# A change to a kernel

A Trainium2 kernel in raw Bass. Each change is traced through the code before it is run; then its result is given, and at the end why.

## The inputs

From the reference program:

~~~python
kernel_name = 'mk_seq_postln_d1_jaxref_r4_2083a7'
~~~

The reference program's inputs, by name, type and shape:

~~~text
L0_attn_x: float32 [8, 1024, 256]
L0_attn_ln_g: float32 [256]
L0_attn_ln_b: float32 [256]
L0_attn_w_qkv: float32 [768, 256]
L0_attn_b_qkv: float32 [768]
L0_attn_w_ent: float32 [1, 256]
L0_attn_b_ent: float32 [1]
L0_attn_w_out: float32 [256, 256]
L0_attn_b_out: float32 [256]
L0_ffn_w_gate: float32 [704, 256]
L0_ffn_w_up: float32 [704, 256]
L0_ffn_w_down: float32 [256, 704]
~~~

## The kernel

This version passes the check below. Parts that the changes do not touch are left out, as marked.

~~~python
from contextlib import ExitStack
import concourse.bass as bass
from concourse import mybir
F32 = mybir.dt.float32
BF16 = mybir.dt.bfloat16
I32 = mybir.dt.int32
ALU = mybir.AluOpType
ACT = mybir.ActivationFunctionType
X = mybir.AxisListType.X
P = 128
B, S, H = 8, 1024, 256
NH, HD = 16, 16
I = 704
BLOCK = 16
TOK = B * S
QUAD = 512
TT = QUAD // P
NQ = TOK // QUAD
KH = H // P
GH = 4
NG = NH // GH
KT = S // P
NB = I // BLOCK
IT = (I + P - 1) // P
IREST = I - (IT - 1) * P
HALF = I // 2
EXP_SCALE = HD ** -0.5 / 0.1
OUT_SCALE = 0.1
MASKED = -1e30
RMAGIC = 0x5F3759DF
C_ROUND = float(2 ** 22 + 4)
MIDS = ((5.0, 1), (3.5, 2), (2.5, 1), (1.75, 2), (1.25, 1), (0.75, 1), (0.25, 1))
Q_PARTS = (0, 0, 1, 1, 0, 2)
K_PARTS = (0, 1, 0, 1, 2, 0)
ROWS = HD * len(Q_PARTS)
MROWS = 3
RING = 4
def steps_of_group():
    out = []
    for qc in range(2):
        for kt in range(TT * (qc + 1)):
            first = max(QUAD * qc, P * kt)
            out.append((qc, kt, first, QUAD * (qc + 1) - first))
    return out
def chunks_of_head():
    out = []
    for qt in range(KT):
        n = P * (qt + 1)
        for k0 in range(0, n, QUAD):
            out.append((qt, k0, min(QUAD, n - k0)))
# ... lines 51 to 57 stand in the diff
    qk_d = nc.dram_tensor("qk_parts", [B * NG, 2, 3, GH * HD, S], BF16, kind="Internal").ap()
    v_d = nc.dram_tensor("v_padded", [B * NG, P, KT, GH * 32], F32, kind="Internal").ap()
    ctx = ExitStack()
    with ctx:
        def sb(name, shape, dt=F32, c=ctx):
            return c.enter_context(nc.sbuf_tensor(name, shape, dt))
        def sem(name, c=ctx):
            return c.enter_context(nc.semaphore(name))
        ident = sb("ident", [P, P])
        identb = sb("identb", [P, P], BF16)
        future = sb("future", [P, P], BF16)
        attn = sb("attn", [P, TOK // P, H])
        wgT = sb("wgT", [P, KH, I])
        wuT = sb("wuT", [P, KH, I])
        wdT = sb("wdT", [P, IT, H])
        phases = (constants, project, attention, weights, feed_forward)
        env = dict(locals())
        constants(nc, env)
        project(nc, env)
        attention(nc, env)
        weights(nc, env)
        feed_forward(nc, env)
def wait_apart(eng, sem, value, fence):
    eng.wait_ge(sem, value)
    if not isinstance(value, int):
        eng.sem_inc(fence, 1)
def before_last(n):
    return 0 if isinstance(n, int) and n == 0 else n - 1
class Chain:
    def __init__(self, eng, sem, base=0):
        self.eng, self.sem, self.base, self.n = eng, sem, base, 0
    def link(self, ins, fence=None):
        self.n += 1
        ins.then_inc(self.sem, 1)
        if fence:
            wait_apart(self.eng, self.sem, self.base + self.n, fence)
        else:
            self.eng.wait_ge(self.sem, self.base + self.n)
def inverse_root(dve, chain, var, eps, work, r):
    v, a, bits = work
    chain.link(dve.tensor_scalar(v, var, eps, None, ALU.add))
    chain.link(dve.tensor_single_scalar(bits, v.bitcast(I32), 1, ALU.logical_shift_right))
    chain.link(dve.tensor_scalar(r.bitcast(I32), bits, -1.0, float(RMAGIC), ALU.mult, ALU.add))
    for _ in range(3):
        chain.link(dve.tensor_tensor(a, r, r, ALU.mult))
        chain.link(dve.scalar_tensor_tensor(out=a, in0=a, scalar=-0.5, in1=v, op0=ALU.mult, op1=ALU.mult))
        chain.link(dve.scalar_tensor_tensor(out=r, in0=a, scalar=1.5, in1=r, op0=ALU.add, op1=ALU.mult))
ROOT_LINKS = 3 + 3 * 3
def constants(nc, env):
    ident, identb, future = env["ident"], env["identb"], env["future"]
    with nc.semaphore("const_step") as const_step, nc.Block() as block:
        @block.gpsimd
        def _(pool):
            ch = Chain(pool, const_step)
            ch.link(pool.memset(ident[:], 0.0))
            ch.link(pool.memset(future[:], 0.0))
            ch.link(pool.affine_select(out=ident[:], in_=ident[:], compare_op=ALU.not_equal, fill=1.0, base=0,
                                       pattern=[[-1, P]], channel_multiplier=1))
            ch.link(pool.affine_select(out=future[:], in_=future[:], compare_op=ALU.is_ge, fill=MASKED, base=0,
                                       pattern=[[-1, P]], channel_multiplier=1))
            ch.link(pool.tensor_copy(identb[:], ident[:]))
def project(nc, env):
    x_q, qk_d, v_d = env["x_q"], env["qk_d"], env["v_d"]
    ident = env["ident"]
    FT = 2 * NH * HD // P
    with ExitStack() as c:
        def sb(name, shape, dt=F32):
            return c.enter_context(nc.sbuf_tensor(name, shape, dt))
        def sem(name):
            return c.enter_context(nc.semaphore(name))
        def pair(name):
            return [sem(f"{name}_{u}") for u in range(2)]
# ... lines 130 to 138 left out
        mv = sb("mv", [P, TT, 2])
# ... lines 140 to 148 left out
        ps = [c.enter_context(nc.psum_tensor(f"ps{k}", [P, QUAD], F32)) for k in range(8)]
        T_BANK, QK_BANK, V_BANK = 0, 2, 6
# ... lines 151 to 154 left out
        step = sem("step")
# ... lines 156 to 173 left out
        with nc.Block() as block:
            @block.sync
            def _(sp):
                for dst, src in ((wqk[:], env["w_qkT"].rearrange("(k p) n -> p k n", p=P)),
# ... lines 178 to 181 left out
                    sp.dma_start(dst, src).then_inc(w_in, 16)
                def load(n, i, u):
                    sp.wait_ge(xn_ready, TT * n - TT)
                    sp.dma_start(xin[:, u], x_q[bass.ds(n, 1)].rearrange("o p t h -> (o p) t h")).then_inc(x_in[u], 16)
                for u in range(2):
                    sp.dma_start(xin[:, u], x_q[u]).then_inc(x_in[u], 16)
                def stores(i):
                    for u in range(2):
                        n = 2 * i + u
                        for ft in range(FT):
                            sp.wait_ge(part3, FT * n + ft + 1)
# ... lines 193 to 198 left out
                        sp.wait_ge(v_gated, TT * (n + 1))
# ... lines 200 to 204 left out
                with sp.Fori(0, NQ // 2 - 1) as i:
                    for u in range(2):
                        sp.wait_ge(xn_ready, TT * (2 * i + u + 1))
# ... lines 208 to 211 left out
                for u in range(2):
                    sp.wait_ge(qk_out[u], 16 * QK_DMAS * NQ // 2)
                    sp.wait_ge(v_out[u], 16 * V_DMAS * NQ // 2)
            @block.vector
            def _(dve):
                links = TT + TT + ROOT_LINKS
                fence = sem("dve_fence1")
                for u in range(2):
                    dve.memset(vp[:, u, :, :, HD:HD + 1], 1.0).then_inc(filled, 1)
                    dve.memset(vp[:, u, :, :, HD + 1:], 0.0).then_inc(filled, 1)
                dve.wait_ge(w_in, 16 * 7)
                dve.wait_ge(filled, 4)
                def norm(n, i, u):
# ... lines 225 to 232 left out
                    dve.scalar_tensor_tensor(out=nmr[:, u], in0=mv[:, :, 0], scalar=-1.0, in1=rstd[:, u],
                                             op0=ALU.mult, op1=ALU.mult).then_inc(norm_ready, 1)
                    dve.wait_ge(norm_ready, n + 1)
                    assert ch.n == links
                def split(n, i, u):
                    for ft in range(FT):
                        dve.wait_ge(part1, FT * n + ft + 1)
                        if ft >= 2:
                            dve.wait_ge(part3, FT * n + ft - 1)
                        else:
                            dve.wait_ge(part3, FT * n)
                        dve.scalar_tensor_tensor(out=rest[:, ft % 2], in0=ps[QK_BANK + ft][:], scalar=bqk[:, ft:ft + 1],
                                                 in1=parts[:, u, ft, 0], op0=ALU.add, op1=ALU.subtract
                                                 ).then_inc(rest_ready, 1)
                    dve.wait_ge(v_out[u], 16 * V_DMAS * i)
                    for t in range(TT):
                        dve.wait_ge(v_ps, TT * n + t + 1)
                        dve.tensor_tensor(vp[:, u, t, :, 0:HD],
                                          ps[V_BANK + t % 2][:, 0:H].rearrange("p (h d) -> p h d", d=HD),
                                          bv[:].rearrange("p (h d) -> p h d", d=HD), ALU.add).then_inc(v_ready, 1)
                    dve.wait_ge(g_ready, TT * (n + 1))
                    ch = Chain(dve, gate_step, 2 * n)
                    ch.link(dve.tensor_scalar(gate[:, u], gate[:, u], 1.0, None, ALU.add))
                    ch.link(dve.reciprocal(gate[:, u], gate[:, u]))
                    dve.tensor_scalar(gate[:, u], gate[:, u], 0.1, 2.0, ALU.max, ALU.min).then_inc(gate_ready, 1)
# ... lines 258 to 266 left out
            def _(pool):
                fence = sem("pool_fence1")
                def norm(n, i, u):
                    pool.wait_ge(xT_ps, KH * before_last(n))
                    wait_apart(pool, norm_ready, n + 1, fence)
                    for t in range(TT):
                        pool.tensor_scalar(xn[:, u, t], xin[:, u, t], rstd[:, u, t:t + 1], nmr[:, u, t:t + 1],
                                           ALU.mult, ALU.add).then_inc(xn_ready, 1)
                def split(n, i, u):
                    for ft in range(FT):
                        wait_apart(pool, rest_ready, FT * n + ft + 1, fence)
                        pool.tensor_scalar(parts[:, u, ft, 1], rest[:, ft % 2], 1.0, 0.0, ALU.mult, ALU.add
                                           ).then_inc(part2, 1)
                        pool.wait_ge(part2, FT * n + ft + 1)
                        pool.tensor_tensor(parts[:, u, ft, 2], rest[:, ft % 2], parts[:, u, ft, 1], ALU.subtract
                                           ).then_inc(part3, 1)
# ... lines 283 to 288 left out
                for u in range(2):
                    split(NQ - 2 + u, NQ // 2 - 1, u)
            @block.scalar
            def _(act):
# ... lines 293 to 295 left out
                def turn(n, i, u):
                    for f in range(KH):
# ... lines 298 to 300 left out
                        act.activation(xnT[:, u, f], ps[T_BANK + f][:], ACT.Identity, bias=lnb[:, f:f + 1],
                                       scale=lng[:, f:f + 1]).then_inc(xT_ready, 1)
                def split(n, i, u):
                    act.wait_ge(qk_out[u], 16 * QK_DMAS * i)
                    for ft in range(FT):
                        act.wait_ge(qk_ps, FT * n + ft + 1)
                        act.activation(parts[:, u, ft, 0], ps[QK_BANK + ft][:], ACT.Identity, bias=bqk[:, ft:ft + 1]
                                       ).then_inc(part1, 1)
                    for t in range(TT):
                        act.wait_ge(v_ready, TT * n + t + 1)
                        act.activation(gate[:, u, t:t + 1], ps[V_BANK + t % 2][:, H:H + 1], ACT.Exp,
                                       bias=nbe[:], scale=-1.0).then_inc(g_ready, 1)
                    act.wait_ge(gate_ready, n + 1)
                    for t in range(TT):
                        v = vp[:, u, t, :, 0:HD]
                        act.activation(v, v, ACT.Copy, scale=gate[:, u, t:t + 1]).then_inc(v_gated, 1)
                turn(0, 0, 0)
                with act.Fori(0, NQ // 2 - 1) as i:
                    for u in range(2):
                        turn(2 * i + u + 1, i + u, 1 - u)
                        split(2 * i + u, i, u)
                turn(NQ - 1, NQ // 2 - 1, 1)
                for u in range(2):
                    split(NQ - 2 + u, NQ // 2 - 1, u)
            @block.tensor
            def _(pe):
                pe.wait_ge(w_in, 16 * 7)
                def turn(n, u):
                    pe.wait_ge(xT_ready, KH * n)
                    for f in range(KH):
                        for t in range(TT):
                            if f == 0:
                                pe.wait_ge(xn_ready, TT * n + t + 1)
                            mm = pe.transpose(ps[T_BANK + f][:, t * P:(t + 1) * P], xn[:, u, t, f * P:(f + 1) * P],
                                              ident[:])
                        mm.then_inc(xT_ps, 1)
                def products(n, u):
                    pe.wait_ge(xT_ready, KH * (n + 1))
                    for ft in range(FT):
                        pe.wait_ge(rest_ready, FT * n)
                        for k in range(KH):
                            mm = pe.matmul(ps[QK_BANK + ft][:], wqk[:, k, ft * P:(ft + 1) * P], xnT[:, u, k],
                                           start=(k == 0), stop=(k == KH - 1))
                        mm.then_inc(qk_ps, 1)
                    for t in range(TT):
                        pe.wait_ge(g_ready, TT * n if t < 2 else TT * n + t - 1)
                        for k in range(KH):
                            mm = pe.matmul(ps[V_BANK + t % 2][:, 0:H + 1], xnT[:, u, k, t * P:(t + 1) * P], wve[:, k],
                                           start=(k == 0), stop=(k == KH - 1))
                        mm.then_inc(v_ps, 1)
                turn(0, 0)
                with pe.Fori(0, NQ // 2 - 1) as i:
                    for u in range(2):
                        turn(2 * i + u + 1, 1 - u)
                        products(2 * i + u, u)
                turn(NQ - 1, 1)
                for u in range(2):
                    products(NQ - 2 + u, u)
# ... lines 359 to 367 stand in the diff
        def sem(name):
            return c.enter_context(nc.semaphore(name))
        qp = sb("qp", [P, NG, GH, S], BF16)
        kp = sb("kp", [P, NG, GH, S], BF16)
        vg = sb("vg", [P, NG, KT, GH * 32])
        pt = sb("pt", [P, RING, GH, QUAD])
        mxc = sb("mxc", [P, 2, GH, NCH])
# ... lines 375 to 385 stand in the diff
        qk_in = [sem(f"qk_in{g}") for g in range(NG)]
        v_in = [sem(f"v_in{g}") for g in range(NG)]
# ... lines 388 to 418 stand in the diff
                sp.wait_ge(ones, NG)
                for g in range(NG):
# ... lines 421 to 600 stand in the diff
    with ExitStack() as c:
        def sb(name, shape, dt=F32):
            return c.enter_context(nc.sbuf_tensor(name, shape, dt))
        def sem(name):
            return c.enter_context(nc.semaphore(name))
        W = IT * H
        raw = sb("raw", [P, 3, W])
        mag = sb("mag", [P, W])
        over = sb("over", [P, W], BF16)
        acc = sb("acc", [P, W], BF16)
        mid = sb("mid", [P, W // BLOCK])
        scale = sb("scale", [P, 3, W // BLOCK])
        ps = [c.enter_context(nc.psum_tensor(f"wps{k}", [P, QUAD], F32)) for k in range(8)]
        raw_in = sem("raw_in")
        padded = sem("padded")
        step = sem("step3")
        fp4_ready = sem("fp4_ready")
        turned = sem("turned")
        copied = sem("copied")
        widths = (IT * H, IT * H, KH * I)
        def moves():
            out = []
            for m, dst in ((0, wgT), (1, wuT)):
                for k in range(KH):
                    for n0 in (0, TT):
                        n1 = min(n0 + TT, IT)
                        out.append((m, [(n * H + k * P, P, P if n < IT - 1 else IREST) for n in range(n0, n1)],
                                    dst[:, k, n0 * P:min(n1 * P, I)], P))
            for t in range(IT):
                w = P if t < IT - 1 else IREST
                out.append((2, [(n * I + t * P, w, P) for n in range(KH)], wdT[0:w, t, :], w))
            return out
        MOVES = moves()
        with nc.Block() as block:
            @block.sync
            def _(sp):
                sp.wait_ge(padded, 2)
                for m, w in ((0, env["w_gate"]), (1, env["w_up"])):
                    v = raw[:, m].rearrange("p (n h) -> p n h", h=H)
                    sp.dma_start(v[:, 0:IT - 1], w[0:(IT - 1) * P].rearrange("(n p) h -> p n h", p=P)).then_inc(raw_in, 16)
                    sp.dma_start(v[0:IREST, IT - 1], w[(IT - 1) * P:I]).then_inc(raw_in, 16)
                sp.dma_start(raw[:, 2, 0:KH * I].rearrange("p (n i) -> p n i", i=I),
                             env["w_down"].rearrange("(n p) i -> p n i", p=P)).then_inc(raw_in, 16)
            @block.gpsimd
            def _(pool):
# ... lines 646 to 648 left out
            def _(dve):
                dve.wait_ge(raw_in, 16 * 5)
                dve.wait_ge(padded, 2)
                ch = Chain(dve, step)
                for m in range(3):
                    w, n = widths[m], widths[m] // BLOCK
                    wide = lambda v: v.rearrange("p (n o) -> p n o", o=1).to_broadcast([P, n, BLOCK])
                    src, a, s, o = (v.rearrange("p (n b) -> p n b", b=BLOCK)
                                    for v in (raw[:, m, 0:w], mag[:, 0:w], acc[:, 0:w], over[:, 0:w]))
                    sc, mi = scale[:, m, 0:n], mid[:, 0:n]
                    ch.link(dve.tensor_reduce(sc, src, X, ALU.max, apply_absolute_value=True))
                    ch.link(dve.tensor_scalar(sc, sc, 1.0 / 6.0, 1e-12, ALU.mult, ALU.max))
                    ch.link(dve.tensor_single_scalar(mag[:, 0:w].bitcast(I32), raw[:, m, 0:w].bitcast(I32), 0x7FFFFFFF,
                                                     ALU.bitwise_and))
                    for k, (middle, times) in enumerate(MIDS):
                        ch.link(dve.tensor_scalar(mi, sc, middle, None, ALU.mult))
                        ch.link(dve.tensor_tensor(s if k == 0 else o, a, wide(mi), ALU.is_gt))
                        if k and times == 1:
                            ch.link(dve.tensor_tensor(s, s, o, ALU.add))
                        elif k:
                            ch.link(dve.scalar_tensor_tensor(out=s, in0=s, scalar=float(times), in1=o, op0=ALU.mult,
# ... lines 670 to 672 left out
                    dve.tensor_tensor(src, a, wide(sc), ALU.mult).then_inc(fp4_ready, 1)
                    dve.wait_ge(fp4_ready, m + 1)
            @block.tensor
            def _(pe):
                for k, (m, srcs, dst, rows) in enumerate(MOVES):
# ... lines 678 to 680 left out
                    at = 0
                    for col, w, n in srcs:
                        mm = pe.transpose(ps[k % 8][0:w, at:at + n], raw[0:n, m, col:col + w], ident[0:n, 0:n])
                        at += n
                    mm.then_inc(turned, 1)
            @block.scalar
            def _(act):
                for k, (m, srcs, dst, rows) in enumerate(MOVES):
                    act.wait_ge(turned, k + 1)
                    act.activation(dst, ps[k % 8][0:rows, 0:sum(n for _, _, n in srcs)], ACT.Copy).then_inc(copied, 1)
def feed_forward(nc, env):
    x_q, out_q = env["x_q"], env["out_q"]
    attn, ident, wgT, wuT, wdT = (env[k] for k in ("attn", "ident", "wgT", "wuT", "wdT"))
    PADI = IT * P
    with ExitStack() as c:
        def sb(name, shape, dt=F32):
            return c.enter_context(nc.sbuf_tensor(name, shape, dt))
        def sem(name):
            return c.enter_context(nc.semaphore(name))
        def pair(name):
            return [sem(f"{name}_{u}") for u in range(2)]
# ... lines 702 to 707 left out
        mv = sb("fmv", [P, TT, 2])
# ... lines 709 to 728 left out
        psum = c.enter_context(nc.psum_tensor("psum3", [P, 8, QUAD], F32))
        GATE, UP, TURN, MIX = 0, 2, 4, 6
# ... lines 731 to 733 left out
        step = sem("fstep")
# ... lines 735 to 755 left out
        def run(eng, body):
            body(-2, 0)
            body(-1, 1)
            with eng.Fori(0, NQ // 2 - 1) as i:
                for u in range(2):
                    body(2 * i + u, u)
            body(NQ - 2, 0)
            body(NQ - 1, 1)
# ... lines 764 to 767 left out
        with nc.Block() as block:
            @block.sync
            def _(sp):
                sp.dma_start(bo[:], env["b_out"].to_broadcast([P, H])).then_inc(bo_in, 16)
                sp.dma_start(woT[:], env["w_outT"].rearrange("(k p) n -> p k n", p=P)).then_inc(wo_in, 16)
                def body(n, u):
                    a, b, last = flags(n)
                    if a:
                        if not isinstance(n, int) or n >= 0:
                            sp.wait_ge(x2_ready, TT * (n + 1))
                        sp.dma_start(xres[:, u], x_q[bass.ds(n + 2, 1)].rearrange("o p t h -> (o p) t h")
                                     ).then_inc(x_in[u], 16)
                    if last:
                        sp.wait_ge(out_ready, TT * (n + 1))
# ... lines 782 to 784 left out
                for u in range(2):
                    sp.wait_ge(stored[u], 16 * NQ // 2)
            @block.tensor
            def _(pe):
                pe.wait_ge(wo_in, 16)
                def turn_xq(m):
# ... lines 791 to 794 left out
                    for f in range(KH):
                        for t in range(TT):
                            mm = pe.transpose(psum[:, MIX + f, t * P:(t + 1) * P],
                                              xq[:, t * H + f * P:t * H + (f + 1) * P], ident[:])
                        mm.then_inc(xqT_ps, 1)
                def turn_attn(m):
# ... lines 801 to 804 left out
                    for f in range(KH):
                        for t in range(TT):
                            mm = pe.transpose(psum[:, TURN + f, t * P:(t + 1) * P], an[:, t, f * P:(f + 1) * P], ident[:])
                        mm.then_inc(aT_ps, 1)
                def project_out(m):
                    pe.wait_ge(aT_ready, 2 * (m + 1))
                    pe.wait_ge(xqT_ready, 2 * m)
                    for p in range(2):
                        for t in (2 * p, 2 * p + 1):
                            for k in range(KH):
                                mm = pe.matmul(psum[:, MIX + p, (t % 2) * H:(t % 2 + 1) * H], aT[:, k, t * P:(t + 1) * P],
                                               woT[:, k], start=(k == 0), stop=(k == KH - 1))
                        mm.then_inc(op_ps, 1)
                def gate_up(m, t):
                    pe.wait_ge(xqT_ready, 2 * (m + 1))
                    pe.wait_ge(h_ready, TT * m + t)
                    for bank, w in ((GATE, wgT), (UP, wuT)):
                        for half in range(2):
                            for k in range(KH):
                                mm = pe.matmul(psum[:, bank + half, 0:HALF], xqT[:, k, t * P:(t + 1) * P],
                                               w[:, k, half * HALF:(half + 1) * HALF], start=(k == 0), stop=(k == KH - 1))
                    mm.then_inc(gu_ps, 1)
                def turn_h(m, t, u, a):
# ... lines 828 to 831 left out
                    for k in range(IT):
                        mm = pe.transpose(psum[:, TURN + k // TT, (k % TT) * P:(k % TT + 1) * P],
                                          hq[:, u, t, k * P:(k + 1) * P], ident[:])
                    mm.then_inc(hT_ps, 1)
                def down(m, t, a):
# ... lines 837 to 844 left out
                    for k in range(IT):
                        rows = P if k < IT - 1 else IREST
                        mm = pe.matmul(psum[:, MIX + t % 2, 0:H], hT[0:rows, t % 2, k * P:(k + 1) * P], wdT[0:rows, k],
                                       start=(k == 0), stop=(k == IT - 1))
                    mm.then_inc(d_ps, 1)
                def body(n, u):
                    a, b, last = flags(n)
# ... lines 852 to 867 left out
            def _(act):
# ... lines 869 to 871 left out
                def take_attn(m):
                    wait_apart(act, aT_ps, 2 * m, fence)
                    act.activation(an[:], attn[:, bass.ds(TT * m, TT)], ACT.Copy).then_inc(an_ready, 1)
                def size_h(n, t):
                    m = TT * (n + 1) + t
                    act.wait_ge(hy_ready, m + 1)
                    act.activation(hm[:, t % 2], h[:, t % 2], ACT.Abs, scale=C_ROUND).then_inc(hm_ready, 1)
                def body(n, u):
                    a, b, last = flags(n)
                    if a:
                        take_attn(n + 2)
                    if b:
                        for f in range(KH):
                            act.wait_ge(xqT_ps, 2 * (n + 1) + f + 1)
                            act.wait_ge(gu_ps, TT * (n + 1))
                            act.activation(xqT[:, f], psum[:, MIX + f], ACT.Copy).then_inc(xqT_ready, 1)
                    if a:
                        for f in range(KH):
                            act.wait_ge(aT_ps, 2 * (n + 2) + f + 1)
                            act.wait_ge(op_ps, 2 * (n + 2))
                            act.activation(aT[:, f], psum[:, TURN + f], ACT.Copy).then_inc(aT_ready, 1)
                    for t in range(TT):
# ... lines 894 to 900 left out
                        if a and t == 1:
                            act.wait_ge(xy_ready, n + 3)
                            act.activation(xm[:], xy[:], ACT.Abs, scale=C_ROUND).then_inc(xm_ready, 1)
                        if b and t:
                            size_h(n, t - 1)
                        if last:
# ... lines 907 to 909 left out
                            act.activation(hT[:, t % 2], psum[:, TURN:TURN + 2].rearrange("p a c -> p (a c)")[:, 0:PADI],
                                           ACT.Copy).then_inc(hT_ready, 1)
# ... lines 912 to 921 left out
            def _(pool):
# ... lines 923 to 926 left out
                def body(n, u):
                    a, b, last = flags(n)
# ... lines 929 to 931 left out
                    if a:
                        if isinstance(n, int) and n < 0:
                            pool.wait_ge(x_in[u], 16)
                        else:
                            pool.wait_ge(x_in[u], 16 * (n // 2 + 2) if isinstance(n, int) else 8 * (n - u) + 32)
# ... lines 937 to 939 left out
                        pool.tensor_tensor(blocks(xy[:]),
                                           attn[:, bass.ds(TT * (n + 2), TT)].rearrange("p t (k b) -> p (t k) b", b=BLOCK),
                                           spread(xi[:], NXB), ALU.mult).then_inc(xy_ready, 1)
# ... lines 943 to 971 left out
            def _(dve):
                fence = sem("dve_fence3")
                ALINKS = 2 * TT + ROOT_LINKS + 2 + 1
                BLINKS = TT * (2 + 1)
                CLINKS = 2 * TT + ROOT_LINKS
                def body(n, u):
                    a, b, last = flags(n)
                    base = ALINKS * min(n + 2, NQ) + BLINKS * min(max(n + 1, 0), NQ) + CLINKS * max(n, 0) \
# ... lines 980 to 1002 left out
                    if a:
                        dve.wait_ge(xr_ready, TT * (n + 3))
                        for p in range(2):
                            dve.wait_ge(op_ps, 2 * (n + 2) + p + 1)
                            dst = xres[:, u, 2 * p:2 * p + 2]
# ... lines 1008 to 1077 left out
~~~

## The check

Each version is built for the chip and then run in the instruction-level simulator with its race detector on. The run must end, and the outputs must be finite and agree with the reference within bounds. A version can fail by a data race, a semaphore race, a deadlock, NaN or inf, wrong values, a read of memory that it has not written, or a refusal by the build. The simulator fills memory that was never written with NaN and refuses most reads of bytes that still belong to an earlier tile. The race detector takes semaphore waits and drains, with what follows from them, as order. Queue order serves between TensorE's matmuls and transposes, except in the row-tile case below; on another engine it does not order a compute instruction's write after an earlier compute instruction's read, whatever the distance. It also counts as data races, when nothing orders them, two engines on one PSUM bank and 32-partition quadrant, reads included; two matmuls from different row tiles of one tiling mode into one bank and quadrant; and two Pool instructions in which different Q7 cores both read or both write the same 16 partitions, the cores being counted from each operand's start partition. A wait on an engine's compute instruction covers its earlier compute instructions. Most reads of SBUF or PSUM bytes last written under another tensor's name are refused, padding included.

## Change 1, to the kernel above

~~~diff
--- before.py
+++ after.py
@@ -51,7 +51,19 @@
     return out
 STEPS = steps_of_group()
 CHUNKS = chunks_of_head()
-NSTEP, NCH = len(STEPS), len(CHUNKS)
+NSTEP = len(STEPS)
+NCH = len(CHUNKS)
+assert NCH == NSTEP
+EARLY = 2
+def order_of_chunks():
+    left = list(range(NCH))
+    out = []
+    for slot in range(NCH):
+        w = STEPS[(slot - EARLY) % NSTEP][3]
+        out.append(next(c for c in left if CHUNKS[c][2] == w))
+        left.remove(out[-1])
+    return out
+ORDER = order_of_chunks()
 def build(nc, x, w_qkT, w_veT, b_qk, b_v, b_ent, ln_g, ln_b, w_outT, b_out, w_gate, w_up, w_down, out):
     x_q = x.rearrange("b s h -> (b s) h").rearrange("(n t p) h -> n p t h", p=P, t=TT)
     out_q = out.rearrange("b s h -> (b s) h").rearrange("(n t p) h -> n p t h", p=P, t=TT)
@@ -359,9 +371,11 @@
 def attention(nc, env):
     qk_d, v_d = env["qk_d"], env["v_d"]
     attn, ident, identb, future = (env[k] for k in ("attn", "ident", "identb", "future"))
-    PAIRS = GH // 2
-    UNITS = NSTEP * PAIRS
-    GCH = NCH * GH
+    EXPS = NSTEP * GH
+    PIECES = NCH * GH
+    BANKS = 3
+    assert EXPS % BANKS == 0 and PIECES % BANKS == 0
+    TURN0, TURN1 = TT + 2, 2
     with ExitStack() as c:
         def sb(name, shape, dt=F32):
             return c.enter_context(nc.sbuf_tensor(name, shape, dt))
@@ -375,11 +389,11 @@
         mtop = sb("mtop", [P, GH, KT // 2])
         mneg = sb("mneg", [P, GH * KT])
         mrest = sb("mrest", [GH * KT, P])
-        mT = sb("mT", [GH * KT, 3, P], BF16)
+        mT = sb("mT", [GH * KT, MROWS, P], BF16)
         oT = sb("oT", [P, 2, QUAD])
         rsum = sb("rsum", [P, TT, GH])
-        MX = [c.enter_context(nc.psum_tensor(f"mx{k}", [P, QUAD], F32)) for k in range(2)]
-        ST = [c.enter_context(nc.psum_tensor(f"st{k}", [P, 2, QUAD], F32)) for k in range(2)]
+        MX = [c.enter_context(nc.psum_tensor(f"mx{k}", [P, QUAD], F32)) for k in range(BANKS)]
+        ST = [c.enter_context(nc.psum_tensor(f"st{k}", [P, QUAD], F32)) for k in range(BANKS)]
         OO = c.enter_context(nc.psum_tensor("oo", [P, QUAD], F32))
         MISC = c.enter_context(nc.psum_tensor("misc", [P, QUAD], F32))
         ones = sem("ones")
@@ -388,31 +402,48 @@
         m_in = [sem(f"m_in{g}") for g in range(NG)]
         piece_ps = sem("piece_ps")
         piece_max = sem("piece_max")
-        step = sem("step2")
+        neg_step = sem("neg_step")
+        split_step = sem("split_step")
+        sum_step = sem("sum_step")
         mneg_ready = sem("mneg_ready")
         mT_ps = sem("mT_ps")
         mT_ready = sem("mT_ready")
         st_ps = sem("st_ps")
-        exp_done = [sem(f"exp_done{k}") for k in range(2)]
-        pv_done = [sem(f"pv_done{k}") for k in range(RING)]
-        o_ps = sem("o_ps")
+        exp_done = sem("exp_done")
+        pv_done = sem("pv_done")
         o_ready = sem("o_ready")
         oT_ps = sem("oT_ps")
         attn_ready = sem("attn_ready")
-        BESIDE = [GCH * (s + 1) // (NSTEP - 1) - GCH * s // (NSTEP - 1) if s < NSTEP - 1 else 0 for s in range(NSTEP)]
-        assert sum(BESIDE) == GCH
+        def run(eng, group):
+            group(0, 0, 2)
+            with eng.Fori(0, B - 1) as b:
+                for k in range(1, NG + 1):
+                    group(b, k, 2)
+            for k in range(1, NG):
+                group(B - 1, k, min(2, NG - 1 - k))
+        def groups(b, k, each, plus=0):
+            return b * (NG * each) + (k * each + plus)
+        def rounds(b, k, each):
+            return b * each + (k // NG + 1) * each
+        def first(b, k):
+            return isinstance(b, int) and b == 0 and k == 0
+        def beside(k, s, left):
+            ahead, slot = divmod(s + EARLY, NSTEP)
+            return (k + ahead + 1, slot) if left > ahead else None
         with nc.Block() as block:
             @block.sync
             def _(sp):
-                def loads(m, g):
+                def loads(b, k):
+                    g = k % NG
                     for dst, parts, w in ((qp, Q_PARTS, 0), (kp, K_PARTS, 1)):
                         for r, part in enumerate(parts):
-                            src = qk_d[bass.ds(NG * m + g, 1), w, part].rearrange("o (j d) t -> (o d) j t", d=HD)
+                            src = qk_d[bass.ds(groups(b, k, 1), 1), w, part].rearrange("o (j d) t -> (o d) j t", d=HD)
                             sp.dma_start(dst[r * HD:(r + 1) * HD, g], src).then_inc(qk_in[g], 16)
-                    sp.dma_start(vg[:, g], v_d[bass.ds(NG * m + g, 1)].rearrange("o p t c -> (o p) t c")
+                    sp.dma_start(vg[:, g], v_d[bass.ds(groups(b, k, 1), 1)].rearrange("o p t c -> (o p) t c")
                                  ).then_inc(v_in[g], 16)
-                def maxima(m, g):
-                    sp.wait_ge(mT_ready, NG * m + g + 1)
+                def maxima(b, k):
+                    g = k % NG
+                    sp.wait_ge(mT_ready, groups(b, k, 1, 1))
                     for r in range(MROWS):
                         sp.dma_start(qp[ROWS + r:ROWS + r + 1, g].rearrange("o j (t q) -> o (j t) q", q=P),
                                      mT[:, r, :]).then_inc(m_in[g], 16)
@@ -421,180 +452,186 @@
                     loads(0, g)
                 maxima(0, 0)
                 with sp.Fori(0, B - 1) as b:
-                    for g in range(NG):
-                        maxima(b if g < NG - 1 else b + 1, (g + 1) % NG)
-                        sp.wait_ge(pv_done[RING - 1], NSTEP // RING * (NG * b + g + 1))
-                        loads(b + 1, g)
-                for g in range(NG - 1):
-                    maxima(B - 1, g + 1)
+                    for k in range(NG):
+                        maxima(b, k + 1)
+                        sp.wait_ge(pv_done, groups(b, k + 1, NSTEP, RING))
+                        loads(b, k + NG)
+                for k in range(1, NG):
+                    maxima(B - 1, k)
             @block.tensor
             def _(pe):
-                def piece(m, g, k):
-                    j, ch = k % GH, k // GH
+                def piece(b, k, slot, j):
+                    g, i = k % NG, GH * slot + j
+                    ch = ORDER[slot]
                     qt, k0, w = CHUNKS[ch]
-                    n = GCH * (NG * m + g) + k
-                    if k == 0:
-                        pe.wait_ge(qk_in[g], 16 * 12 * (m + 1))
-                    if isinstance(n, int) and n < 2:
-                        pass
-                    else:
-                        pe.wait_ge(piece_max, n - 1)
+                    if i == 0:
+                        pe.wait_ge(qk_in[g], rounds(b, k, 16 * 2 * len(Q_PARTS)))
+                    pe.wait_ge(piece_max, groups(b, k, PIECES, i + 1))
                     diag = k0 + w == P * (qt + 1)
-                    mm = pe.matmul(MX[k % 2][:, 0:w], qp[0:ROWS, g, j, qt * P:(qt + 1) * P],
+                    mm = pe.matmul(MX[i % BANKS][:, 0:w], qp[0:ROWS, g, j, qt * P:(qt + 1) * P],
                                    kp[0:ROWS, g, j, k0:k0 + w], start=True, stop=not diag)
                     if diag:
-                        mm = pe.matmul(MX[k % 2][:, w - P:w], identb[:], future[:], start=False, stop=True)
+                        mm = pe.matmul(MX[i % BANKS][:, w - P:w], identb[:], future[:], start=False, stop=True)
                     mm.then_inc(piece_ps, 1)
-                def turn_maxima(n, first=False):
-                    pe.wait_ge(mneg_ready, n + 1)
-                    if not first:
-                        pe.wait_ge(attn_ready, 2 * n - 1)
+                def turn_maxima(b, k):
+                    pe.wait_ge(mneg_ready, groups(b, k, 1, 1))
+                    if not first(b, k):
+                        pe.wait_ge(attn_ready, groups(b, k, 2))
                     pe.transpose(MISC[0:GH * KT, 0:P], mneg[:], ident[:]).then_inc(mT_ps, 1)
-                def scores(m, g, s):
+                def scores(b, k, s, j):
                     qc, kt, q0, w = STEPS[s]
+                    g, i = k % NG, GH * s + j
+                    if i == 0:
+                        pe.wait_ge(m_in[g], rounds(b, k, 16 * MROWS))
+                    pe.wait_ge(exp_done, groups(b, k, EXPS, i + 1))
+                    bank = ST[i % BANKS]
+                    diag = q0 == kt * P
+                    mm = pe.matmul(bank[:, 0:w], kp[0:ROWS + MROWS, g, j, kt * P:(kt + 1) * P],
+                                   qp[0:ROWS + MROWS, g, j, q0:q0 + w], start=True, stop=not diag)
+                    if diag:
+                        mm = pe.matmul(bank[:, 0:P], future[:], identb[:], start=False, stop=True)
+                    mm.then_inc(st_ps, 1)
+                def sums(b, k, s):
+                    qc, kt, q0, w = STEPS[s]
+                    g = k % NG
                     if s == 0:
-                        pe.wait_ge(m_in[g], 16 * MROWS * (m + 1))
-                    for hp in range(PAIRS):
-                        v = PAIRS * s + hp
-                        pe.wait_ge(exp_done[hp], NSTEP * (NG * m + g) + s)
-                        for jj in range(2):
-                            mm = pe.matmul(ST[hp][:, jj, 0:w], kp[0:ROWS + MROWS, g, 2 * hp + jj, kt * P:(kt + 1) * P],
-                                           qp[0:ROWS + MROWS, g, 2 * hp + jj, q0:q0 + w], start=True,
-                                           stop=(q0 != kt * P))
-                            if q0 == kt * P:
-                                mm = pe.matmul(ST[hp][:, jj, 0:P], future[:], identb[:], start=False, stop=True)
-                        mm.then_inc(st_ps, 1)
-                def sums(m, g, s):
-                    qc, kt, q0, w = STEPS[s]
-                    n = NG * m + g
-                    if s == 0:
-                        pe.wait_ge(v_in[g], 16 * (m + 1))
+                        pe.wait_ge(v_in[g], rounds(b, k, 16))
                     if kt == 0:
-                        pe.wait_ge(o_ready, 2 * n + qc)
-                    for hp in range(PAIRS):
-                        pe.wait_ge(exp_done[hp], NSTEP * n + s + 1)
+                        pe.wait_ge(o_ready, groups(b, k, 2, qc + 1))
+                    pe.wait_ge(exp_done, groups(b, k, EXPS, BANKS + GH * (s + 1)))
                     at = q0 - QUAD * qc
                     last = kt == TT * (qc + 1) - 1
                     for j in range(GH):
                         mm = pe.matmul(OO[32 * j:32 * j + 32, at:at + w], vg[:, g, kt, 32 * j:32 * j + 32],
                                        pt[:, s % RING, j, 0:w], start=(kt == 0), stop=last)
-                    mm.then_inc(pv_done[s % RING], 1)
-                def turn_sums(n, qc, after_maxima):
-                    pe.wait_ge(o_ready, 2 * n + qc + 1)
-                    pe.wait_ge(attn_ready, 2 * n + qc)
-                    if after_maxima:
-                        pe.wait_ge(mT_ready, n + 2)
+                    mm.then_inc(pv_done, 1)
+                def turn_sums(b, k, qc):
+                    pe.wait_ge(o_ready, groups(b, k, 2, qc + 2))
+                    pe.wait_ge(attn_ready, groups(b, k, 2, qc + 1))
+                    pe.wait_ge(mT_ready, groups(b, k, 1, qc + 1))
                     for t in range(TT):
                         mm = pe.transpose(MISC[:, t * P:(t + 1) * P], oT[:, qc, t * P:(t + 1) * P], ident[:])
                     mm.then_inc(oT_ps, 1)
-                def group(m, g, nxt):
-                    n = NG * m + g
-                    k = 0
+                def group(b, k, left):
                     for s in range(NSTEP):
-                        scores(m, g, s)
-                        if nxt:
-                            for _ in range(BESIDE[s]):
-                                piece(nxt[0], nxt[1], k)
-                                k += 1
-                        if s >= 1:
-                            sums(m, g, s - 1)
-                        if s == TT + 2:
-                            turn_sums(n, 0, False)
-                    if nxt:
-                        turn_maxima(n + 1)
-                    sums(m, g, NSTEP - 1)
-                    turn_sums(n, 1, bool(nxt))
-                for k in range(GCH):
-                    piece(0, 0, k)
-                turn_maxima(0, first=True)
-                with pe.Fori(0, B - 1) as b:
-                    for g in range(NG):
-                        group(b, g, (b, g + 1) if g < NG - 1 else (b + 1, 0))
-                for g in range(NG):
-                    group(B - 1, g, (B - 1, g + 1) if g < NG - 1 else None)
+                        at = beside(k, s, left)
+                        for j in range(GH):
+                            scores(b, k, s, j)
+                            if at:
+                                piece(b, *at, j)
+                        if s:
+                            sums(b, k, s - 1)
+                        elif not first(b, k):
+                            sums(b, k - 1, NSTEP - 1)
+                        if s == TURN1 and not first(b, k):
+                            turn_sums(b, k - 1, 1)
+                        if s == TURN0:
+                            turn_sums(b, k, 0)
+                        if s == NSTEP - EARLY and left:
+                            turn_maxima(b, k + 1)
+                pe.sem_inc(pv_done, RING)
+                pe.sem_inc(mT_ps, 1)
+                for i in range(PIECES):
+                    piece(0, 0, i // GH, i % GH)
+                turn_maxima(0, 0)
+                for i in range(EARLY * GH):
+                    piece(0, 1, i // GH, i % GH)
+                run(pe, group)
+                sums(B - 1, NG - 1, NSTEP - 1)
+                pe.wait_ge(o_ready, 2 * B * NG + 1)
+                for t in range(TT):
+                    mm = pe.transpose(MISC[:, t * P:(t + 1) * P], oT[:, 1, t * P:(t + 1) * P], ident[:])
+                mm.then_inc(oT_ps, 1)
             @block.scalar
             def _(act):
-                def group(m, g):
-                    n = NG * m + g
+                def take(b, k, qc):
+                    s = TT - 1 if qc == 0 else NSTEP - 1
+                    act.wait_ge(pv_done, groups(b, k, NSTEP, RING + s + 1))
+                    if not first(b, k):
+                        act.wait_ge(oT_ps, groups(b, k, 2, qc - 1))
+                    act.activation(oT[:, qc], OO[:], ACT.Copy).then_inc(o_ready, 1)
+                def group(b, k, left):
                     for s, (qc, kt, q0, w) in enumerate(STEPS):
-                        act.wait_ge(pv_done[s % RING], NSTEP // RING * n + s // RING)
-                        for hp in range(PAIRS):
-                            act.wait_ge(st_ps, UNITS * n + PAIRS * s + hp + 1)
-                            act.activation(pt[:, s % RING, 2 * hp:2 * hp + 2, 0:w], ST[hp][:, :, 0:w], ACT.Exp,
-                                           scale=EXP_SCALE).then_inc(exp_done[hp], 1)
-                with act.Fori(0, B) as b:
-                    for g in range(NG):
-                        group(b, g)
+                        act.wait_ge(pv_done, groups(b, k, NSTEP, s + 1))
+                        for j in range(GH):
+                            i = GH * s + j
+                            act.wait_ge(st_ps, groups(b, k, EXPS, i + 1))
+                            act.activation(pt[:, s % RING, j, 0:w], ST[i % BANKS][:, 0:w], ACT.Exp,
+                                           scale=EXP_SCALE).then_inc(exp_done, 1)
+                        if s == TT:
+                            take(b, k, 0)
+                        if s == 0 and not first(b, k):
+                            take(b, k - 1, 1)
+                act.sem_inc(exp_done, BANKS)
+                act.sem_inc(o_ready, 1)
+                run(act, group)
+                take(B - 1, NG - 1, 1)
             @block.gpsimd
             def _(pool):
                 for g in range(NG):
                     pool.memset(kp[ROWS:ROWS + MROWS, g], 1.0).then_inc(ones, 1)
             @block.vector
             def _(dve):
-                MLINKS, FLINKS = 5, 1
-                def pieces(m, g, ks):
-                    n = NG * m + g
-                    for k in ks:
-                        j, ch = k % GH, k // GH
-                        w = CHUNKS[ch][2]
-                        dve.wait_ge(piece_ps, GCH * n + k + 1)
-                        dve.tensor_reduce(mxc[:, g % 2, j, ch:ch + 1], MX[k % 2][:, 0:w], X, ALU.max
-                                          ).then_inc(piece_max, 1)
-                def maxima(m, g, ch):
-                    n = NG * m + g
-                    h = KT // 2
-                    dve.wait_ge(piece_max, GCH * (n + 1))
-                    dve.wait_ge(mT_ps, n)
+                half = KT // 2
+                def piece(b, k, slot, j):
+                    g, i = k % NG, GH * slot + j
+                    ch = ORDER[slot]
+                    dve.wait_ge(piece_ps, groups(b, k, PIECES, i + 1))
+                    dve.tensor_reduce(mxc[:, g % 2, j, ch:ch + 1], MX[i % BANKS][:, 0:CHUNKS[ch][2]], X, ALU.max
+                                      ).then_inc(piece_max, 1)
+                def negate(b, k):
+                    g = k % NG
+                    ch = Chain(dve, neg_step, groups(b, k, 2))
+                    dve.wait_ge(piece_max, groups(b, k + 1, PIECES, BANKS))
+                    dve.wait_ge(mT_ps, groups(b, k, 1, 1))
                     mv = mneg[:].rearrange("p (j t) -> p j t", j=GH)
-                    two = mxc[:, g % 2, :, h:].rearrange("p j (t a) -> p j t a", a=2)
+                    two = mxc[:, g % 2, :, half:].rearrange("p j (t a) -> p j t a", a=2)
                     ch.link(dve.tensor_tensor(mtop[:], two[:, :, :, 0], two[:, :, :, 1], ALU.max))
-                    ch.link(dve.tensor_scalar(mv[:, :, 0:h], mxc[:, g % 2, :, 0:h], -1.0, None, ALU.mult))
-                    dve.tensor_scalar(mv[:, :, h:], mtop[:], -1.0, None, ALU.mult).then_inc(mneg_ready, 1)
-                    dve.wait_ge(mT_ps, n + 1)
-                    dve.wait_ge(m_in[(g - 1) % NG], 16 * MROWS * (m + 1 if g else m))
+                    ch.link(dve.tensor_scalar(mv[:, :, 0:half], mxc[:, g % 2, :, 0:half], -1.0, None, ALU.mult))
+                    dve.tensor_scalar(mv[:, :, half:], mtop[:], -1.0, None, ALU.mult).then_inc(mneg_ready, 1)
+                def split(b, k):
+                    ch = Chain(dve, split_step, groups(b, k, 3))
+                    dve.wait_ge(mT_ps, groups(b, k, 1, 2))
+                    if not first(b, k):
+                        dve.wait_ge(m_in[(k - 1) % NG], rounds(b, k - 1, 16 * MROWS))
                     src = MISC[0:GH * KT, 0:P]
                     ch.link(dve.tensor_copy(mT[:, 0, :], src))
                     ch.link(dve.tensor_tensor(mrest[:], src, mT[:, 0, :], ALU.subtract))
                     ch.link(dve.tensor_copy(mT[:, 1, :], mrest[:]))
                     dve.tensor_tensor(mT[:, 2, :], mrest[:], mT[:, 1, :], ALU.subtract).then_inc(mT_ready, 1)
-                def take(n, qc):
-                    s = TT - 1 if qc == 0 else NSTEP - 1
-                    dve.wait_ge(pv_done[s % RING], NSTEP // RING * n + s // RING + 1)
-                    dve.tensor_copy(oT[:, qc], OO[:]).then_inc(o_ready, 1)
-                def finish(m, g, qc, ch):
-                    n = NG * m + g
-                    dve.wait_ge(oT_ps, 2 * n + qc + 1)
+                def finish(b, k, qc):
+                    g = k % NG
+                    dve.wait_ge(oT_ps, groups(b, k, 2, qc + 1))
                     o4 = MISC[:].rearrange("p (t j c) -> p t j c", t=TT, j=GH)
-                    ch.link(dve.reciprocal(rsum[:], o4[:, :, :, HD]))
-                    dst = attn[:, bass.ds(KT * m + TT * qc, TT), g * GH * HD:(g + 1) * GH * HD]
+                    Chain(dve, sum_step, groups(b, k, 2, qc)).link(dve.reciprocal(rsum[:], o4[:, :, :, HD]))
+                    dst = attn[:, bass.ds(b * KT + (k // NG * KT + TT * qc), TT), g * GH * HD:(g + 1) * GH * HD]
                     dve.tensor_tensor(dst.rearrange("p t (j d) -> p t j d", d=HD), o4[:, :, :, 0:HD],
                                       rsum[:].rearrange("p t (j o) -> p t j o", o=1).to_broadcast([P, TT, GH, HD]),
                                       ALU.mult).then_inc(attn_ready, 1)
-                def group(m, g, nxt):
-                    n = NG * m + g
-                    base = MLINKS * (n + 1) + 2 * FLINKS * n
-                    f1 = Chain(dve, step, base)
-                    k = 0
+                def group(b, k, left):
                     for s in range(NSTEP):
-                        if nxt:
-                            pieces(nxt[0], nxt[1], range(k, k + BESIDE[s]))
-                            k += BESIDE[s]
-                        if s == TT:
-                            take(n, 0)
-                        if s == TT + 2:
-                            finish(m, g, 0, f1)
-                    if nxt:
-                        maxima(nxt[0], nxt[1], f1)
-                        assert f1.n == MLINKS + FLINKS
-                    take(n, 1)
-                    finish(m, g, 1, f1)
-                pieces(0, 0, range(GCH))
-                maxima(0, 0, Chain(dve, step, 0))
-                with dve.Fori(0, B - 1) as b:
-                    for g in range(NG):
-                        group(b, g, (b, g + 1) if g < NG - 1 else (b + 1, 0))
-                for g in range(NG):
-                    group(B - 1, g, (B - 1, g + 1) if g < NG - 1 else None)
+                        at = beside(k, s, left)
+                        if at:
+                            for j in range(GH):
+                                piece(b, *at, j)
+                        if s == TURN1 and not first(b, k):
+                            finish(b, k - 1, 1)
+                        if s == TURN0:
+                            finish(b, k, 0)
+                        if left and s == NSTEP - EARLY - 1:
+                            negate(b, k + 1)
+                        if left and s == NSTEP - EARLY:
+                            split(b, k + 1)
+                dve.sem_inc(piece_max, BANKS)
+                dve.sem_inc(attn_ready, 1)
+                for i in range(PIECES):
+                    piece(0, 0, i // GH, i % GH)
+                negate(0, 0)
+                split(0, 0)
+                for i in range(EARLY * GH):
+                    piece(0, 1, i // GH, i % GH)
+                run(dve, group)
+                finish(B - 1, NG - 1, 1)
 def weights(nc, env):
     ident = env["ident"]
     wgT, wuT, wdT = env["wgT"], env["wuT"], env["wdT"]
~~~

### Trace

1. Hunks in order.
   - Top level: adds `EARLY = 2`, `order_of_chunks`, `ORDER`, and asserts `NCH == NSTEP`.
   - Constants: `PAIRS`, `UNITS` and `GCH` give way to `EXPS`, `PIECES`, `BANKS = 3`, `TURN0 = 6` and `TURN1 = 2`.
   - PSUM: `MX` and `ST` become three one-bank tensors each. `OO` and `MISC` stay.
   - Semaphores: `step` splits into `neg_step`, `split_step` and `sum_step`. `exp_done` and `pv_done` become single counters, and `o_ps` goes.
   - Helpers: `run`, `groups`, `rounds`, `first`, `beside`.
   - sync: the loop indexes k with `k % NG`.
   - tensor: pieces run two slots ahead, and the last sums and turn of a group move into the next group. A hand-written tail follows `run`.
   - scalar: takes over `take` (the copy of `OO` to `oT`).
   - vector: `negate`, `split`, `finish` and seeded counters.

2. `order_of_chunks`. The widths of STEPS are 512, 384, 256, 128, then 512 five times, 384, 256, 128. The chunks by qt are 128, 256, 384, 512, 512+128, 512+256, 512+384, 512+512. Each list has 12 entries: six of 512 and two each of 384, 256 and 128. `next(...)` therefore never runs dry. `mxc` is still indexed by `ch`, so `negate` finds the same columns.

3. PSUM space: 3 + 3 + 1 + 1 = 8 banks of 2 KiB, exactly the PSUM. 48 is a multiple of 3, so bank `i % BANKS` runs on across groups.

4. Group sequence. `run` gives (0,0), then k = 1..4 for b = 0..6, then (7,1), (7,2), (7,3): 1 + 28 + 3 = 32 groups. Let n = 4b + k. `left` is 2, then 2, 1, 0 for the last three. `beside` at s = 0..9 gives slots 2..11 of n+1, and at s = 10, 11 slots 0, 1 of n+2. The prologue does all of group 0 and slots 0, 1 of group 1. Every piece is issued once, in the same order on PE and DVE.

5. Is a bank of `MX` reused too early? `piece_max` is seeded with 3. Piece i waits for 48n + i + 1, so pieces through i-3 are reduced, and that is the former user of the bank. Scores use the same arithmetic with `exp_done` seeded by 3. `sums` waits for `BANKS + GH * (s + 1)`, which means all four exps of step s. These counts hold.

6. `pt` ring: the exp of step s waits for `pv_done` of 12n + s + 1 with a seed of 4, so sums s-4 are finished. Sync's reload waits for 12(n+1) + 4, all sums of group n, and earlier scores precede them on PE. `rounds` gives 192 per round for `qk_in`, matching 12 DMAs of 16. `m_in` gets 48 per round.

7. `OO` and `oT`. `o_ready` is seeded with 1, so take(n,0) brings 2n+2 and take(n,1) brings 2n+3. `sums` at `kt == 0` waits for 2n + qc + 1, the preceding take. `take` waits for `oT_ps` of 2n + qc - 1, the turn of the same `oT` half one group before. ACT can reach each take: take(n,0) at s = 4 needs sums(n,3), which PE issues after scores(n,4), already exponentiated. take(n-1,1) needs sums(n-1,11), issued after scores(n,0). No cycle appears.

8. Maxima. `negate` waits for `piece_max` of 48(n+1) + 3 and for `mT_ps` of n+1 (seed 1), the former transpose of `mneg`. `split` waits for `mT_ps` of n+2 and for the DMAs that read the previous `mT`. Chain bases are 2n, 3n and 2n + qc with 2, 3 and 1 links; they agree. DVE's `split(n+1)` at s = 10 follows the pieces PE issues before `turn_maxima`, so neither side blocks.

9. `MISC` has three PE writers and DVE readers. `turn_maxima` of group n waits for `attn_ready` of 2n. With the seed of 1 that means 2n-1 finishes, the last being finish(n-1,0). `turn_sums(n,0)` waits for 2n+1, so finish(n-1,1), and for `mT_ready` n+1. `turn_sums(n,1)` waits for 2n+2, so finish(n,0), and for `mT_ready` n+2. Inside `run` each overwrite follows the former read.

10. The PE tail does not call `turn_sums`. It says `pe.wait_ge(o_ready, 2 * B * NG + 1)` and then transposes `oT[:, 1, ...]` into `MISC[:, t * P:(t + 1) * P]`. The value 65 is met by take(31,1), so `oT` is right. The `mT_ready` wait is not needed, since there is no group 32. The `attn_ready` wait would be for 64, meaning finish(31,0). Is that order supplied some other way?

11. finish(31,0) runs on DVE at s = 6 of group (7,3). It waits for `oT_ps` of 63, then reads `MISC` twice: `dve.reciprocal(rsum[:], o4[:, :, :, HD])` and the multiply that increments `attn_ready` to 64. For the tail to be ordered, something PE waits on after that must follow from DVE.
    - PE after turn_sums(31,0): scores of s = 7..11 wait on `exp_done` (ACT), and sums on `exp_done`. The `kt == 0` waits on `o_ready` fall at s = 0 and s = 4 only.
    - `left` is 0, so no `piece` waits on `piece_max`, and no `turn_maxima` waits on `mneg_ready` or `attn_ready`.
    - ACT waits on `pv_done`, `st_ps` and `oT_ps`, all from PE. take(31,1) asks for `oT_ps` of 62 only.
    - Sync's last `maxima(7,3)` waits for `mT_ready` 32, which is before finish(31,0).

    No path leads from finish(31,0) to PE.

12. So the final transposes write bank `MISC`, all 128 partitions, unordered with two VectorE reads of the same bytes and bank. The PSUM page of the Trainium skill says different engines on one bank and quadrant are not arbitrated by the hardware. Time would usually separate them by five steps, but the race detector counts only waits.

13. A second face of the same gap: finish(31,1) writes `rsum`, which the multiply of finish(31,0) reads. In earlier groups `oT_ps` carried that order through PE's `attn_ready` wait; here it does not. The detector does not order a DVE write after an earlier DVE read by queue.

14. Remaining places. The seeds (`pe.sem_inc(pv_done, RING)` and the like) come from the engine that also increments that counter, ahead of its other increments, and each counter has one producing engine. `ones` still gates the first loads. ACT may read PSUM and write SBUF for `take`. Lines between the hunks that declare `mxc` and the other buffers are partly left out, but nothing here depends on them.

15. Weighing: the loop counts, bank rotation and progress agree, so the kernel should build and run to its end, probably with the right numbers. The tail's unordered write of `MISC` against finish(31,0) exists on every schedule in the order relation, since no wait links them. A data race on `MISC` is forecast, with `rsum` behind it.

Verdict before the run: it fails with a data race (chance of passing: 5 in 100).

### Result

The version failed with a data race.

~~~text
PsumBankConflict: PSUM bank conflict (core 0): PE WRITE(misc) and the earlier DVE READ(misc) both use PSUM bank 7, partitions 0-31, and nothing orders them: the earlier instruction is DVE instruction #2402 and engine PE is only synchronized with DVE instructions through #2400.
Prior Instruction I-7719 : DVE TensorTensor wait:S[sum_step]>=63 out=[dt.float32@attn_set+14528:[[16384, 128], [256, 4], [1, 64]]] in=[dt.float32@misc_set:[[512, 128], [32, 16], [1, 16]], dt.float32@rsum_set:[[16, 128], [1, 16], [0, 16]]] op=AluOpType.mult  update:S[attn_ready]++1
Current Instruction I-4818 :  PE Matmult wait:S[o_ready]>=65 out=[dt.float32@misc_set:[[512, 128], [1, 128]]] in=[dt.float32@ident_set:[[128, 128], [1, 128]], dt.float32@oT_set+512:[[1024, 128], [1, 128]]] start_tensor_calc=True stop_tensor_calc=True is_transpose=True tile_size=(128, 128) tile_position=(0, 0) 
~~~

## Trying a fix

Steps 10 to 12 of the trace found this fault. The read is DVE instruction #2402, the multiply of `finish(B - 1, NG - 1, 0)` that brings `attn_ready` to 64; PE knows DVE only through #2400. The tail's transpose waits for `o_ready` of 65 alone, so it needs `attn_ready` of `2 * B * NG`.

~~~diff
--- before.py
+++ after.py
@@ -540,4 +540,5 @@
                 sums(B - 1, NG - 1, NSTEP - 1)
                 pe.wait_ge(o_ready, 2 * B * NG + 1)
+                pe.wait_ge(attn_ready, 2 * B * NG)
                 for t in range(TT):
                     mm = pe.transpose(MISC[:, t * P:(t + 1) * P], oT[:, 1, t * P:(t + 1) * P], ident[:])
~~~

The seed of 1 and the 63 finishes through finish(31,0) make `attn_ready` 64, so the wait is met without finish(31,1) and cannot deadlock. It orders the transposes after both reads of `MISC`, and through `oT_ps` the write of `rsum` in finish(31,1) after its former read. The body of `run` already has these waits. What remains is a second fault in the group sequence that the first report hid, since the run stopped near the end of attention. Chance of passing: 88 in 100.

The patched version passed the check.

The run confirms that the wait for 64 ends the report; the patched version was not run on a chip. The forecast's "What remains is a second fault" states a risk as a fact: the run found none. The patch cures the fault and gives up only the unordered overlap of the tail's transposes with finish(31,0). The wait could also stand before the tail's `sums`, which it would hold back needlessly.

## Why change 1 failed

The deciding rule is the one on the PSUM page of the Trainium skill: two engines on one bank and quadrant are not arbitrated, so an overlap raises `PSUM_COLLISION` and can corrupt reads. A chip is exposed; five score steps probably separate the pair there (not run).

In the starting kernel the last group too went through `turn_sums(n, 1, bool(nxt))`, whose unseeded `attn_ready` wait of 2n + 1 covered the former read.

The trace in hindsight. The forecast was right and by the right cause. Steps 10 and 11 decided it.

Step 12's "the race detector counts only waits" is false: drains and TensorE queue order count too; neither links this pair.

Step 13's second fault, the `rsum` write of finish(31,1), was not reported; the patched version orders it through the added `attn_ready` wait and the last increment of `oT_ps`. The pass is consistent with the bank rotation and progress of steps 5 to 8. Step 14's statement that the lines which declare `mxc` and the other buffers are partly left out is false: `mxc` and the other buffers of `attention` are declared in lines that are printed, between the hunks or in them. Nothing rested on it.

To carry over. When a software pipeline's last iteration is copied out by hand, compare its waits with those of the function it replaces: a dropped wait is harmless only if another path supplies the order it gave, such as that of a buffer's former reader before its next writer, or if no access is left for it to order.
